# Skipping the row gathers of chunks that no edge fills: a runtime count of used chunks, conditional gathers on the Pool queue and new completion semaphores in `fetch`

A Trainium2 kernel in raw Bass, reviewed for correctness before it was run.

## The reference

~~~python
import numpy as np
import jax
import jax.numpy as jnp
def _softmax(x, axis=-1):
    return jax.nn.softmax(x, axis=axis)
def _gelu(x):
    return jax.nn.gelu(x, approximate=True)
def _silu(x):
    return jax.nn.silu(x)
def _sigmoid(x):
    return jax.nn.sigmoid(x)
def _layernorm(x, axis=-1, eps=1e-05):
    m = jnp.mean(x, axis=axis, keepdims=True)
    v = jnp.var(x, axis=axis, keepdims=True)
    return (x - m) / jnp.sqrt(v + eps)
def _scatter_add(tgt, idx, src, axis=0):
    return tgt.at[idx].add(src)
def _segment_sum(src, seg, n):
    return jax.ops.segment_sum(src, seg, n)
kernel_name = 'mk_gnn_preln_d2_gnn_r8_1e8d78'
def setup_inputs(seed: int=0):
    np.random.seed(seed)
    _w = jnp.asarray
    def _rec_inputs():
        import jax
        import jax.numpy as jnp
        _gk = jax.random.key(seed)
        x = -0.0001126 + 1 * jax.random.normal(jax.random.fold_in(_gk, 1), (3750, 256), jnp.float32)
        src = jax.random.randint(jax.random.fold_in(_gk, 2), (120000,), 0, 3750, jnp.int32)
        dst = jnp.minimum((3750 * jax.random.uniform(jax.random.fold_in(_gk, 3), (120000,)) ** 2.0).astype(jnp.int32), 29999)
        _o = jnp.argsort(dst, stable=True)
        src = src[_o]
        dst = dst[_o]
        edge_type_8 = jax.random.randint(jax.random.fold_in(_gk, 12), (120000,), 0, 8, jnp.int32)
        return (x, src, dst, edge_type_8)
    x, src, dst, edge_type_8 = _rec_inputs()
    def _L0_gnn_setup():
        import jax, jax.numpy as jnp
        import numpy as np
        N_NODES = 3750
        N_EDGES = 60000
        IN_FEAT = 256
        OUT_FEAT = 256
        N_RELS = 8
        N_HEADS = 4
        HEAD_DIM = OUT_FEAT // N_HEADS
        LEAKY_SLOPE = 0.2
        key = jax.random.key(seed)
        ks = jax.random.split(key, 8)
        inputs = jax.random.normal(ks[0], (N_NODES, IN_FEAT), dtype=jnp.float32)
        conv_weights = jax.random.normal(ks[1], (N_RELS, N_HEADS, IN_FEAT, HEAD_DIM), dtype=jnp.float32) * (1.0 / np.sqrt(IN_FEAT))
        attn_l = jax.random.normal(ks[2], (N_RELS, N_HEADS, HEAD_DIM), dtype=jnp.float32) * 0.1
        attn_r = jax.random.normal(ks[3], (N_RELS, N_HEADS, HEAD_DIM), dtype=jnp.float32) * 0.1
        h_bias = jax.random.normal(ks[4], (OUT_FEAT,), dtype=jnp.float32) * 0.02
        edge_src = jax.random.randint(ks[5], (N_EDGES,), 0, N_NODES, dtype=jnp.int32)
        edge_dst = jax.random.randint(ks[6], (N_EDGES,), 0, N_NODES, dtype=jnp.int32)
        edge_type = jax.random.randint(ks[7], (N_EDGES,), 0, N_RELS, dtype=jnp.int32)
        return {'inputs': inputs, 'conv_weights': conv_weights, 'attn_l': attn_l, 'attn_r': attn_r, 'h_bias': h_bias, 'edge_src': edge_src, 'edge_dst': edge_dst, 'edge_type': edge_type}
    _L0_gnn_all = _L0_gnn_setup()
    _L0_gnn_in = {k: v for k, v in _L0_gnn_all.items() if k in ('conv_weights', 'attn_l', 'attn_r', 'h_bias')}
    del _L0_gnn_all
    def _L1_gnn_setup():
        import jax, jax.numpy as jnp
        import numpy as np
        N_NODES = 2500
        N_EDGES = 80000
        D = 256
        N_RELS = 8
        N_BASES = 4
        LN_EPS = 1e-05
        key = jax.random.key(seed)
        ks = jax.random.split(key, 8)
        node_feats = jax.random.normal(ks[0], (N_NODES, D), dtype=jnp.float32)
        src = jax.random.randint(ks[1], (N_EDGES,), 0, N_NODES, dtype=jnp.int32)
        dst = jax.random.randint(ks[2], (N_EDGES,), 0, N_NODES, dtype=jnp.int32)
        edge_types = jax.random.randint(ks[3], (N_EDGES,), 0, N_RELS, dtype=jnp.int32)
        basis = jax.random.normal(ks[4], (N_BASES, D, D), dtype=jnp.float32) * (1.0 / np.sqrt(D))
        comp = jax.random.normal(ks[5], (N_RELS, N_BASES), dtype=jnp.float32) * (1.0 / np.sqrt(N_BASES))
        loop_w = jax.random.normal(ks[6], (D, D), dtype=jnp.float32) * (1.0 / np.sqrt(D))
        h_bias = jnp.zeros((D,), dtype=jnp.float32)
        ln_gamma = jnp.ones((D,), dtype=jnp.float32)
        ln_beta = jnp.zeros((D,), dtype=jnp.float32)
        return {'node_feats': node_feats, 'src': src, 'dst': dst, 'edge_types': edge_types, 'basis': basis, 'comp': comp, 'loop_w': loop_w, 'h_bias': h_bias, 'ln_gamma': ln_gamma, 'ln_beta': ln_beta}
    _L1_gnn_all = _L1_gnn_setup()
    _L1_gnn_in = {k: v for k, v in _L1_gnn_all.items() if k in ('basis', 'comp', 'loop_w', 'h_bias', 'ln_gamma', 'ln_beta')}
    del _L1_gnn_all
    return {'x': x, 'src': src, 'dst': dst, 'edge_type_8': edge_type_8, 'L0_gnn_conv_weights': _L0_gnn_in['conv_weights'], 'L0_gnn_attn_l': _L0_gnn_in['attn_l'], 'L0_gnn_attn_r': _L0_gnn_in['attn_r'], 'L0_gnn_h_bias': _L0_gnn_in['h_bias'], 'L1_gnn_basis': _L1_gnn_in['basis'], 'L1_gnn_comp': _L1_gnn_in['comp'], 'L1_gnn_loop_w': _L1_gnn_in['loop_w'], 'L1_gnn_h_bias': _L1_gnn_in['h_bias'], 'L1_gnn_ln_gamma': _L1_gnn_in['ln_gamma'], 'L1_gnn_ln_beta': _L1_gnn_in['ln_beta']}
def reference(x, src, dst, edge_type_8, L0_gnn_conv_weights, L0_gnn_attn_l, L0_gnn_attn_r, L0_gnn_h_bias, L1_gnn_basis, L1_gnn_comp, L1_gnn_loop_w, L1_gnn_h_bias, L1_gnn_ln_gamma, L1_gnn_ln_beta):
    import jax
    import jax.numpy as jnp
    def _L0_gnn_ref(inputs, conv_weights, attn_l, attn_r, h_bias, edge_src, edge_dst, edge_type):
        import jax, jax.numpy as jnp
        import numpy as np
        N_NODES = 3750
        N_EDGES = 60000
        IN_FEAT = 256
        OUT_FEAT = 256
        N_RELS = 8
        N_HEADS = 4
        HEAD_DIM = OUT_FEAT // N_HEADS
        LEAKY_SLOPE = 0.2
        feat_all = jnp.einsum('ni,rhid->rnhd', inputs, conv_weights)
        feat_src_e = feat_all[edge_type, edge_src]
        feat_dst_e = feat_all[edge_type, edge_dst]
        el = jnp.sum(feat_src_e * attn_l[edge_type], axis=-1)
        er = jnp.sum(feat_dst_e * attn_r[edge_type], axis=-1)
        e = jax.nn.leaky_relu(el + er, negative_slope=LEAKY_SLOPE)
        m = jax.ops.segment_max(e, edge_dst, num_segments=N_NODES)
        ex = jnp.exp(e - m[edge_dst])
        denom = jax.ops.segment_sum(ex, edge_dst, num_segments=N_NODES)
        alpha = ex / denom[edge_dst]
        h = jax.ops.segment_sum(alpha[..., None] * feat_src_e, edge_dst, num_segments=N_NODES)
        h = h.reshape(N_NODES, OUT_FEAT) + h_bias
        return h
    def _L1_gnn_ref(node_feats, src, dst, edge_types, basis, comp, loop_w, h_bias, ln_gamma, ln_beta):
        import jax, jax.numpy as jnp
        import numpy as np
        N_NODES = 2500
        N_EDGES = 80000
        D = 256
        N_RELS = 8
        N_BASES = 4
        LN_EPS = 1e-05
        W = jnp.einsum('rb,bio->rio', comp, basis)
        h_all = jnp.einsum('ni,rio->nro', node_feats, W)
        msgs = h_all[src, edge_types]
        agg = jax.ops.segment_sum(msgs, dst, num_segments=node_feats.shape[0])
        rgcn_out = agg + node_feats @ loop_w + h_bias
        h = jax.nn.gelu(rgcn_out + node_feats, approximate=False)
        mu = jnp.mean(h, axis=-1, keepdims=True)
        var = jnp.mean(jnp.square(h - mu), axis=-1, keepdims=True)
        return (h - mu) * jax.lax.rsqrt(var + LN_EPS) * ln_gamma + ln_beta
    h = jnp.maximum(_layernorm(x, axis=-1), 0.0)
    x = x + _L0_gnn_ref(h, L0_gnn_conv_weights, L0_gnn_attn_l, L0_gnn_attn_r, L0_gnn_h_bias, src, dst, edge_type_8)
    h = jnp.maximum(_layernorm(x, axis=-1), 0.0)
    x = x + _L1_gnn_ref(h, src, dst, edge_type_8, L1_gnn_basis, L1_gnn_comp, L1_gnn_loop_w, L1_gnn_h_bias, L1_gnn_ln_gamma, L1_gnn_ln_beta)
    return x
_drawn_inputs = setup_inputs
def setup_inputs(seed=0):
    import zlib
    import numpy as np
    out = dict(_drawn_inputs(seed))
    spreads = {'L1_gnn_h_bias': (0.0, 0.455), 'L1_gnn_ln_gamma': (1.0, 0.2), 'L1_gnn_ln_beta': (0.0, 0.1)}
    factors = {'L0_gnn_h_bias': 2.68}
    for name, (base, spread) in spreads.items():
        noise = np.random.default_rng([zlib.crc32(name.encode()), seed]).standard_normal(out[name].shape)
        drawn = base * np.exp(spread * noise) if base else spread * noise
        out[name] = jnp.asarray(drawn.astype(out[name].dtype))
    for name, factor in factors.items():
        out[name] = (out[name] * factor).astype(out[name].dtype)
    return out
~~~

## The kernel before

This version passed the check below.

Parts that the change does not touch are left out, as marked.

~~~python
from contextlib import ExitStack
import concourse.bass as bass
import numpy as np
from concourse import mybir
N, E, D, NREL, NH, HD = 3750, 120000, 256, 8, 4, 64
NB = 30
TAIL = N - (NB - 1) * 128
PAIRS = (E + NB * 255) // 256
CH = 2 * PAIRS
G = 32
GROUPS = [(k, min(G, CH - k)) for k in range(0, CH, G)]
KT = -(-CH // 128)
ER, EC = 125, 960
EP = E + 128
ROW0 = D + NH
FAR = 1048576.0
NEG = -1e30
CUT = 1e31
BIG = float(2.0**100)
F32, I32, BF16, FR = mybir.dt.float32, mybir.dt.int32, mybir.dt.bfloat16, mybir.dt.float32r
UPPER = -4096
ALU = mybir.AluOpType
ACT = mybir.ActivationFunctionType
AX = mybir.AxisListType.X
VE, TE = mybir.EngineType.DVE, mybir.EngineType.PE
class Queue:
    def __init__(self, sem, lag=0):
        self.items, self.sem, self.n, self.lag = [], sem, 0, lag
    def __call__(self, fn, *waits):
        if self.lag and self.n >= self.lag:
            waits = (*waits, (self.sem, self.n + 1 - self.lag))
        self.n += 1
        self.items.append((fn, waits, (self.sem, 1)))
        return (self.sem, self.n)
    def quiet(self, fn, *waits):
        self.items.append((fn, waits, None))
    def dma(self, stream, fn, *waits):
        stream[1] += 16
        self.items.append((fn, waits, (stream[0], 16)))
        return (stream[0], stream[1])
    def last(self):
        return (self.sem, self.n)
    def play(self, eng):
        seen = {}
        for fn, waits, inc in self.items:
            for w in waits:
                if w is not None and seen.get(w[0].num, 0) < w[1]:
                    eng.wait_ge(w[0], w[1])
                    seen[w[0].num] = w[1]
            ins = fn(eng)
            if inc is not None:
                ins.then_inc(inc[0], inc[1])
def program(nc, x, src, dst, et, w0, al, ar, hb0, basis, comp, loopw, hb1, gam, bet, out):
    tab0 = nc.dram_tensor("tab0", [NB * 128 * NREL, ROW0], F32).ap()
    tab1 = nc.dram_tensor("tab1", [NB * 128 * NREL, D], F32).ap()
    w1d = nc.dram_tensor("w1d", [128, 18 * 256], F32).ap()
    sdst = nc.dram_tensor("sdst", [EP, 1], F32).ap()
    skey = nc.dram_tensor("skey", [EP, 1], F32).ap()
    okey = nc.dram_tensor("okey", [E], F32).ap()
    place = nc.dram_tensor("place", [N, 1], F32).ap()
    dlt = nc.dram_tensor("dlt", [KT * 128, 128], BF16).ap()
    qd = nc.dram_tensor("qd", [KT * 128, 127], F32).ap()
    lastd = nc.dram_tensor("lastd", [1 + KT * 128], F32).ap()
    contd = nc.dram_tensor("contd", [KT * 128 + 1], F32).ap()
    maskd = nc.dram_tensor("maskd", [6, KT * 128], F32).ap()
    rtot = nc.dram_tensor("rtot", [ER], F32).ap()
    ctx = ExitStack()
    with ctx:
        def sb(name, shape, dt=F32):
            return ctx.enter_context(nc.sbuf_tensor(name, shape, dt))
        def sem(name):
            return ctx.enter_context(nc.semaphore(name))
        def stream(name):
            return [sem(name), 0]
        def over(name, shape, dt, at):
            return nc.alloc_sbuf_tensor_at(name, shape, dt, offset=at)[tuple(slice(None) for _ in shape)]
        X = sb("X", [128, NB, D])
        acc_at = nc.sbuf_base
        ACC = sb("ACC", [128, NB * ROW0])
        z_at = nc.sbuf_base
        Z = sb("Z", [128, 2 * G * ROW0])
        FE = Z[:, :].rearrange("p (s k f) -> p s k f", s=2, f=ROW0)
        ST = Z[:, 0:2 * NREL * ROW0].rearrange("p (s r f) -> p s r f", s=2, f=ROW0)
        z0 = 2 * NREL * ROW0
        W0 = Z[:, z0:z0 + 4096].rearrange("p (c n) -> p c n", c=2)
        BAS = Z[:, z0 + 4096:z0 + 6144].rearrange("p (c b o) -> p c b o", c=2, b=4)
        PRD = Z[:, z0 + 6144:z0 + 8192]
        OHZ = sb("OHZ", [128, 2 * G * 128])
        OH = OHZ[:, :].rearrange("p (s k d) -> p s k d", s=2, d=128)
        W1 = OHZ[:, 0:4608].rearrange("p (c n) -> p c n", c=2)
        ERB = ACC[:, 6656:6656 + NB * 32]
        DLB = OHZ[:, G * 128:].bitcast(BF16).rearrange("p (s k e) -> p s k e", s=2, e=128)
        ALR = (OHZ[:, 4800:6848], Z[:, z0 + 4096:z0 + 6144])
        DN, SN, TN, KN, JN = (OHZ[0:ER, EC * i:EC * (i + 1)] for i in range(5))
        TK = OHZ[:, 4800:5824].rearrange("p (t e) -> p t e", e=128)
        TL = OHZ[:, 5824:6848].rearrange("p (t e) -> p t e", e=128)
        H = OHZ[:, 6848:7360].rearrange("p (s f) -> p s f", s=2)
        HT = OHZ[:, 7360:7872].rearrange("p (s f) -> p s f", s=2)
        ER3 = sb("ER3", [128, 3, NB * 32], BF16)
        idb = sb("idb", [128, 128], BF16)
        DL = sb("DL", [128, KT * 128], BF16)
        KI = sb("KI", [128, KT * 128], I32)
        TD = sb("TD", [128, KT, 128])
# ... lines 104 to 111 left out
        WH = (over("wh0", [128, 2, 2048], FR, acc_at), over("wh1", [128, 2, 2304], FR, z_at + 4 * z0))
        WX = (over("wx0", [128, 2, 2048], FR, z_at + 4 * z0 + 32768), over("wx1", [128, 2, 2304], FR, z_at + 4 * z0 + 18432))
        HX = (over("hx0", [128, 2, 2, 256], FR, acc_at + 16384), over("hx1", [128, 2, 2, 256], FR, z_at + 4 * z0 + 36864))
        HM = [t[:, a:a + 512].rearrange("p (s f) -> p s f", s=2) for t, a in ((ACC, 5120), (OHZ, 5632))]
        MT = (ACC[:, 5632:7680], OHZ[:, 4608:5632])
# ... lines 117 to 129 left out
        nbf = sb("nbf", [128, NB])
        nbi = sb("nbi", [128, NB], I32)
        nch = sb("nch", [128, NB])
        inc = sb("inc", [128, NB])
        zer = sb("zer", [128, NB])
        bse = sb("bse", [128, NB])
# ... lines 136 to 138 left out
        off = sb("off", [128, KT])
        offi = sb("offi", [128, KT], I32)
        bkc = sb("bkc", [128, KT])
        bkt = sb("bkt", [KT, 128])
        b260 = sb("b260", [KT, 32], I32)
        b32 = sb("b32", [KT, 64], I32)
        ki7 = sb("ki7", [128, G], I32)
        TH = sb("TH", [128, G, NREL])
        ERM = sb("ERM", [128, G, 32])
        TLB = ERM[:, 0:16, :].rearrange("p k r -> p (k r)").bitcast(BF16).rearrange("p (t e) -> p t e", e=128)
        ERS = sb("ERS", [128, G * 4])
        EV = sb("EV", [128, G * 4])
        E2 = sb("E2", [128, G * 4])
        QQ = sb("QQ", [128, 129])
        FW = sb("FW", [128, 128])
        BW = sb("BW", [128, 128])
        MX = sb("MX", [128, 128])
        ZR = sb("ZR", [128, 128])
        EX = sb("EX", [128, 128])
        PK = sb("PK", [128, 2])
        RV = sb("RV", [1, 2, 128])
        MK = sb("MK", [1, 6, 128])
        MA = sb("MA", [128, 6, KT])
        MB = sb("MB", [128, 4, KT])
        MC = sb("MC", [128, 2, KT])
        sf = sb("sf", [1, 128])
        tb = sb("tb", [1, 128])
        CF = sb("CF", [1, 2, 128])
        CC = sb("CC", [128, 2])
        g4 = sb("g4", [1, 8, 4])
        sp4 = sb("sp4", [1, 4])
        F4 = sb("F4", [128, 4])
        nxi = sb("nxi", [ER, 1], I32)
        nxt = sb("nxt", [ER, 1])
        vio = sb("vio", [1, 1])
        flag = sb("flag", [1, 1], I32)
        qi = TH[0:ER, :, :].rearrange("p k r -> p (k r)").bitcast(I32).rearrange("p (a q) -> p a q", a=2)
        qf_ = ERM[0:ER, 0:16, :].rearrange("p k r -> p (k r)").rearrange("p (a q) -> p a q", a=4)
        qc = sb("qc", [ER, 8])
        qn = sb("qn", [ER, 2], I32)
        qs = FW[0:ER, 0:60].rearrange("p (a n) -> p a n", a=2)
        PB = [ctx.enter_context(nc.psum_tensor(f"PB{i}", [128, 512], F32)) for i in range(8)]
        V, S, P = (Queue(sem(f"s_{n}"), lag=2) for n in ("dve", "act", "pool"))
        T, Y = (Queue(sem(f"s_{n}")) for n in ("pe", "sp"))
        d_e, d_w, d_m = (stream(f"d_{n}") for n in ("edges", "weights", "misc"))
        d_a, d_b = stream("d_attn"), stream("d_basis")
        d_x = [stream(f"d_x{i}") for i in range(4)]
        d_key, d_dst, d_off, d_w1 = (stream(f"d_{n}") for n in ("key", "dst", "off", "w1"))
        d_dlt, d_mk, d_qd = stream("d_dlt"), stream("d_mk"), stream("d_qd")
        d_wj = [stream(f"d_wj{j}") for j in range(5)]
        d_m1, d_m2, d_m3, d_m4 = (stream(f"d_m{i}") for i in range(4))
        d_gm, d_gq = stream("d_gm"), stream("d_gq")
        d_dlb = [stream("d_dlb0"), stream("d_dlb1")]
        d_tab = [stream("d_tab0"), stream("d_tab1")]
        d_fe = [[stream(f"d_fe{i}{j}") for j in range(4)] for i in range(2)]
        d_out = stream("d_out")
        def v(fn, *w):
            return V(fn, V.last(), *w)
        zx = V(lambda e: e.memset(X[:, NB - 1, :], 0.0))
        zn = V(lambda e: e.memset(nxi[:, :], 1 << 20))
        full = (NB - 1) * 128
        got_x = {}
        def load_x(i, a, b):
            t = Y.dma(d_x[i], lambda e: e.dma_start(X[:, a:b, :], x[a * 128:b * 128, :].rearrange("(b p) f -> p b f", p=128)))
            got_x.update({k: t for k in range(a, b)})
        load_x(0, 0, 6)
        Y.dma(d_e, lambda e: e.dma_start(DN.bitcast(I32), dst.rearrange("(p c) -> p c", c=EC)))
        Y.dma(d_e, lambda e: e.dma_start(SN.bitcast(I32), src.rearrange("(p c) -> p c", c=EC)))
        Y.dma(d_e, lambda e: e.dma_start(nxi[0:ER - 1, :], dst[EC:E].rearrange("(p c) -> p c", c=EC)[:, 0:1]), zn)
        got_e = Y.dma(d_e, lambda e: e.dma_start(TN.bitcast(I32), et.rearrange("(p c) -> p c", c=EC)))
        load_x(1, 6, 14)
        load_x(2, 14, NB - 1)
# ... lines 211 to 238 left out
        def chunk_masks():
            i = MA[:, 0, :].bitcast(I32)
            v(lambda e: e.tensor_copy(i, kid[:, :]), consts)
            v(lambda e: e.tensor_scalar(i, i, G - 1, None, ALU.bitwise_and))
            v(lambda e: e.tensor_copy(MA[:, 1, :], i))
            v(lambda e: e.tensor_scalar(MC[:, 0, :], MA[:, 1, :], 0.0, None, ALU.is_gt))
            v(lambda e: e.tensor_scalar(MA[:, 1, :], MA[:, 1, :], G - 1.0, None, ALU.is_lt))
            v(lambda e: e.tensor_scalar(MA[:, 2, :], kid[:, :], CH - 1.0, None, ALU.not_equal))
            v(lambda e: e.tensor_tensor(MC[:, 1, :], MA[:, 1, :], MA[:, 2, :], ALU.mult))
        def norm_scale(a, b):
# ... lines 249 to 251 left out
            return v(lambda e: e.scalar_tensor_tensor(nmr[:, a:b], mv[:, a:b, 0], -1.0, rs[:, a:b], ALU.mult, ALU.mult))
        def split(raw, hi, rest, tmp, *waits):
            m = V(lambda e: e.tensor_scalar(tmp.bitcast(I32), raw.bitcast(I32), UPPER, None, ALU.bitwise_and), V.last(), *waits)
            a = S(lambda e: e.activation(hi, tmp, ACT.Copy), m)
            return a, v(lambda e: e.tensor_tensor(rest, raw, tmp, ALU.subtract))
# ... lines 257 to 270 left out
        def first_norm(k):
            if k in norm0:
                return norm0[k]
            a = k
            b = min(a + 3 if a else 6, NB)
            for k in range(a, b):
                V(lambda e, k=k: e.bn_stats(st6[:, k, :], X[:, k, :]), got_x[k])
# ... lines 278 to 302 left out
        def sort_if_needed(e):
# ... lines 304 to 322 left out
            def piece(i, second):
                link, done = chain(q_c[second], i * (28 if second else 26))
                e.dma_start(di, dst[bass.ds(i * ER, ER)].rearrange("(p o) -> p o", o=1)).then_inc(q_l[second], 16)
                e.dma_start(dr, dst[bass.ds(i * ER, ER)].rearrange("(o q) -> o q", o=1).to_broadcast([ER, ER]))\
                    .then_inc(q_l[second], 16)
                if second:
                    e.dma_start(key, okey[bass.ds(i * ER, ER)].rearrange("(p o) -> p o", o=1)).then_inc(q_l[second], 16)
                hold(q_l[second], (i + 1) * (48 if second else 32))
                e.indirect_dma_start(cnt, None, place, bass.IndirectOffsetOnAxis(ap=di, axis=0)).then_inc(q_g[second], 16)
                link(e.tensor_copy(dcf, di))
                link(e.tensor_copy(drf[:, 0:ER], dr))
# ... lines 334 to 343 left out
                link(e.tensor_copy(qn[:, 0:1], last))
                e.indirect_dma_start(place, bass.IndirectOffsetOnAxis(ap=qn[:, 0:1], axis=0), new, None,
                                     bounds_check=N - 1, oob_is_err=False).then_inc(q_s[second], 16)
                if second:
                    link(e.tensor_tensor(pos, cnt, rank, ALU.add))
                    link(e.tensor_copy(qn[:, 1:2], pos))
                    at = bass.IndirectOffsetOnAxis(ap=qn[:, 1:2], axis=0)
                    e.indirect_dma_start(sdst, at, dcf, None).then_inc(q_p[second], 16)
                    e.indirect_dma_start(skey, at, key, None).then_inc(q_p[second], 16)
                    hold(q_p[second], (i + 1) * 32)
                hold(q_s[second], (i + 1) * 16)
                assert done[0] == (28 if second else 26), done
            with e.If(e.value_load(flag[0:1, 0:1], min_val=0, max_val=E) > 0):
                link, done = chain(q_a[0], 0)
                link(e.memset(drf, -1.0))
# ... lines 359 to 364 left out
                e.wait_ge(q_0, 16)
                with e.Fori(0, E // ER) as i:
                    piece(i, 0)
                e.dma_start(qs[:, 0, :], nodes).then_inc(q_0, 16)
# ... lines 369 to 385 left out
                e.wait_ge(q_0, 80)
                with e.Fori(0, E // ER) as i:
                    piece(i, 1)
        state = {}
        def edge_steps():
            k = V(lambda e: e.scalar_tensor_tensor(KN, SN.bitcast(I32), 8.0, TN.bitcast(I32), ALU.mult, ALU.add), got_e)
            f = V(lambda e: e.tensor_copy(JN, DN.bitcast(I32)), got_e)
            Y.dma(d_key, lambda e: e.dma_start(skey[0:E, 0].rearrange("(p c) -> p c", c=EC), KN), k)
            Y.dma(d_key, lambda e: e.dma_start(okey.rearrange("(p c) -> p c", c=EC), KN), k)
            Y.dma(d_dst, lambda e: e.dma_start(sdst[0:E, 0].rearrange("(p c) -> p c", c=EC), JN), f)
            yield
            pad = V(lambda e: e.memset(SN[0:1, 0:128], 0.0), k)
            pad2 = V(lambda e: e.memset(SN[0:1, 128:256], FAR), k)
            stored_k = Y.dma(d_key, lambda e: e.dma_start(skey[E:EP, 0].rearrange("(p c) -> p c", p=1), SN[0:1, 0:128]), pad)
            stored_d = Y.dma(d_dst, lambda e: e.dma_start(sdst[E:EP, 0].rearrange("(p c) -> p c", p=1), SN[0:1, 128:256]), pad2)
            state["minus"] = V(lambda e: e.memset(MK[0:1, 0, 0:1], -1.0))
            chunk_masks()
            V(lambda e: e.tensor_copy(stt[:, 0:1], zer[:, 0:1]), consts)
            for b in range(1, NB):
                v(lambda e, b=b: e.tensor_scalar(TN, JN, 128.0 * b, 0.0, ALU.is_lt, ALU.add,
                                                 accum_out=cnp[0:ER, b:b + 1]), f)
                if b % 2 == 0:
                    yield
            v(lambda e: e.tensor_copy(nxt[:, :], nxi[:, :]))
            v(lambda e: e.scalar_tensor_tensor(TN[:, 0:EC - 1], JN[:, 0:EC - 1], 0.0, JN[:, 1:EC], ALU.add, ALU.is_gt,
                                               accum_out=cnp[0:ER, 30:31]))
            v(lambda e: e.tensor_tensor(cnp[0:ER, 31:32], JN[:, EC - 1:EC], nxt[:, :], ALU.is_gt))
            m = T(lambda e: e.matmul(PB[5][:, 256:288], ones[0:ER, :], cnp[0:ER, 0:32], start=True, stop=True),
                  V.last(), consts, state["free5"])
            V(lambda e: e.tensor_copy(stt[:, 0:NB], PB[5][:, 256:256 + NB]), m)
            v(lambda e: e.memset(stt[:, NB:NB + 1], float(E)))
            V(lambda e: e.tensor_reduce(vio[:, :], PB[5][0:1, 286:288], AX, ALU.add), m)
            state["flag"] = v(lambda e: e.tensor_copy(flag[:, :], vio[:, :]))
            state["free5"] = V.last()
            v(lambda e: e.scalar_tensor_tensor(nbf[:, :], stt[:, 1:NB + 1], 255.0, stt[:, 0:NB], ALU.add, ALU.subtract))
            v(lambda e: e.tensor_copy(nbi[:, :], nbf[:, :]))
            v(lambda e: e.tensor_scalar(nbi[:, :], nbi[:, :], 8, 1, ALU.arith_shift_right, ALU.logical_shift_left))
            v(lambda e: e.tensor_copy(nch[:, :], nbi[:, :]))
            v(lambda e: e.tensor_tensor_scan(inc[:, :], nch[:, :], zer[:, :], 0.0, ALU.add, ALU.add))
            v(lambda e: e.tensor_tensor(bse[:, :], inc[:, :], nch[:, :], ALU.subtract))
            v(lambda e: e.scalar_tensor_tensor(bse[:, :], bse[:, :], -128.0, stt[:, 0:NB], ALU.mult, ALU.add))
            yield
            kb = kid[:, :].unsqueeze(2).to_broadcast([128, KT, NB])
            def over(t):
                return t[:, :].unsqueeze(1).to_broadcast([128, KT, NB])
            v(lambda e: e.tensor_tensor(t830[:, :, :], over(inc), kb, ALU.is_le))
            v(lambda e: e.tensor_reduce(bk[:, :], t830[:, :, :], AX, ALU.add))
            v(lambda e: e.tensor_tensor(t830[:, :, :], over(io30),
                                        bk[:, :].unsqueeze(2).to_broadcast([128, KT, NB]), ALU.is_equal))
            v(lambda e: e.tensor_tensor(t830[:, :, :], t830[:, :, :], over(bse), ALU.mult))
            v(lambda e: e.tensor_reduce(off[:, :], t830[:, :, :], AX, ALU.add))
            v(lambda e: e.scalar_tensor_tensor(off[:, :], kid[:, :], 128.0, off[:, :], ALU.mult, ALU.add))
            v(lambda e: e.tensor_scalar(off[:, :], off[:, :], float(E), None, ALU.min))
            o = v(lambda e: e.tensor_copy(offi[:, :], off[:, :]))
            v(lambda e: e.tensor_scalar(lo[:, :], bk[:, :], 128.0, None, ALU.mult))
            b_ = v(lambda e: e.tensor_scalar(bkc[:, :], bk[:, :], float(NB - 1), None, ALU.min))
            m = T(lambda e: e.transpose(PB[5][0:KT, 256:384], bkc[:, :], ident[:, :]), b_, consts, state["free5"])
            V(lambda e: e.tensor_copy(bkt[:, :], PB[5][0:KT, 256:384]), m)
            v(lambda e: e.tensor_scalar(b32[:, :], bkt[:, 0:128:2], float(ROW0), None, ALU.mult))
            v(lambda e: e.tensor_scalar(b260[:, :], b32[:, 1:64:2], 16, None, ALU.logical_shift_left))
            v(lambda e: e.tensor_tensor(b260[:, :], b260[:, :], b32[:, 0:64:2], ALU.bitwise_or))
            state["blocks"] = v(lambda e: e.tensor_scalar(b32[:, :], bkt[:, 0:128:2], 32.0, None, ALU.mult))
            state["free5"] = V.last()
            yield
            P.quiet(sort_if_needed, state["flag"], stored_d, stored_k)
            for t in range(KT):
                at = bass.IndirectOffsetOnAxis(ap=offi[:, t:t + 1], axis=0)
                P.dma(d_off, lambda e, t=t, at=at: e.indirect_dma_start(TD[:, t, :], None, sdst, at), o, stored_d)
                got = P.dma(d_off, lambda e, t=t, at=at: e.indirect_dma_start(TK[:, t, :], None, skey, at), o, stored_k)
            for _ in range(4):
                yield
            loc = V(lambda e: e.tensor_tensor(TL[:, :, :], TD[:, :, :],
                                              lo[:, :].unsqueeze(2).to_broadcast([128, KT, 128]), ALU.subtract), got)
# ... lines 459 to 461 left out
            for t in range(KT):
                m1 = T(lambda e, t=t: e.transpose(PB[5][:, 256:384], TL[:, t, :], ident[:, :]), loc, state["free5"])
                m2 = T(lambda e, t=t: e.transpose(PB[5][:, 384:512], TK[:, t, :], ident[:, :]), got, state["free5"])
                V(lambda e, t=t: e.tensor_copy(DL[:, 128 * t:128 * t + 128], PB[5][:, 256:384]), m1, m2)
                state["free5"] = V(lambda e, t=t: e.tensor_copy(KI[:, 128 * t:128 * t + 128], PB[5][:, 384:512]), m2)
                yield
            state["edges"] = state["tk"] = V.last()
# ... lines 469 to 502 left out
        def w1_steps():
            for c in range(2):
                for r in range(NREL):
                    o = PRD[:, 256 * r:256 * r + 256]
                    P(lambda e, c=c, r=r, o=o: e.tensor_scalar(o, BAS[:, c, 0, :], cmp_[:, 4 * r:4 * r + 1], None, ALU.mult),
                      got_m, state["basis"], state["folded"], state.get("w1"))
                    for b in range(1, 4):
                        P(lambda e, c=c, b=b, r=r: e.tensor_scalar(
# ... lines 511 to 515 left out
        for c in range(2):
            Y.dma(d_w1, lambda e, c=c: e.dma_start(w1d[:, 2304 * c + 2048:2304 * c + 2304],
                                                   loopw.rearrange("(c p) o -> c p o", p=128)[c]))
        def table(layer, got_wts, norm, side=()):
            hx, hm, wh, wx = HX[layer], HM[layer], WH[layer], WX[layer]
            side = list(side)
            width = ROW0 if layer == 0 else D
            dst_tab = (tab0, tab1)[layer].rearrange("(b p r) f -> b p r f", p=128, r=NREL)
            tr, cp, hh, free, done, hi = {}, {}, {}, {}, {}, {}
            def relu(b):
                s = b % 2
                hh[b] = S(lambda e: e.activation(H[:, s, :], X[:, b, :], ACT.Relu, bias=nmr[:, b:b + 1],
                                                 scale=rs[:, b:b + 1]),
                          norm(b), tr.get(b - 2), done.get(b - 2))
            def head(b):
                s = b % 2
                for c in range(2):
                    tr[b] = T(lambda e, c=c: e.transpose(PB[6 + s][:, 128 * c:128 * c + 128],
                                                         H[:, s, 128 * c:128 * c + 128], ident[:, :]),
                              hh[b], consts, cp.get(b - 2))
                t = PB[6 + s][:, 0:256]
                m = V(lambda e: e.tensor_scalar(hm[:, s, :].bitcast(I32), t.bitcast(I32), UPPER, None, ALU.bitwise_and),
                      tr[b], hi.get(b - 2))
                hi[b] = S(lambda e: e.activation(hx[:, 0, s, :], hm[:, s, :], ACT.Copy), m, free.get(("mm", b - 2)))
                cp[b] = v(lambda e: e.tensor_tensor(hx[:, 1, s, :], t, hm[:, s, :], ALU.subtract),
                          free.get(("mm", b - 2)))
            def product(b, o, n, parts, *waits):
                s, last = b % 2, None
                for i in range(2):
                    for c in range(2):
                        for u in range(2 - i):
                            last = T(lambda e, i=i, c=c, u=u: e.matmul(
                                o, hx[:, i, s, 128 * c:128 * c + 128], parts[u](c),
                                start=(i == 0 and c == 0 and u == 0), stop=(i == 1 and c == 1)),
                                hi[b], cp[b], *waits)
                return last
            def rows_of(b, j):
                s = b % 2
                m = product(b, PB[j][:, :], 512, [lambda c, w=w: w[:, c, 512 * j:512 * j + 512] for w in (wh, wx)],
                            *got_wts(j), free.get((j, b - 1)))
                o, i = ST[:, s, 2 * j:2 * j + 2, 0:D], PB[j][:, :].rearrange("p (r f) -> p r f", r=2)
                if j < 1:
                    free[(j, b)] = V(lambda e: e.tensor_copy(o, i), m, stored.get(b - 2))
                else:
                    free[(j, b)] = S(lambda e: e.activation(o, i, ACT.Copy), m, stored.get(b - 2))
            def tail(b):
                s = b % 2
                n = 64 if layer == 0 else 256
                m = product(b, PB[4][:, 0:n], n, [lambda c, w=w: w[:, c, :] if layer == 0 else w[:, c, 2048:2304]
                                                  for w in ((weh, wex) if layer == 0 else (wh, wx))],
                            *got_wts(4), free.get((4, b - 1)))
                free[("mm", b)] = m
                if layer == 0:
                    V(lambda e: e.tensor_copy(ST[:, s, :, D:ROW0], PB[4][:, 0:32].rearrange("p (r h) -> p r h", h=4)), m)
                    V(lambda e: e.tensor_copy(ERB[:, 32 * b:32 * b + 32], PB[4][:, 32:64]), m, *parts0(3), *parts0(4))
                    free[(4, b)] = V.last()
                else:
                    a = ACC[:, ROW0 * b:ROW0 * b + D]
                    V(lambda e: e.tensor_tensor(a, PB[4][:, 0:D], H[:, s, :], ALU.add), m, hh[b])
                    free[(4, b)] = V.last()
                    done[b] = v(lambda e: e.tensor_tensor(a, a, rows[:, 1, :], ALU.add))
                stored[b] = Y.dma(d_tab[s], lambda e: e.dma_start(
                    dst_tab[b], ST[:, s, :, 0:width]), free[(3, b)], V.last())
            stored = {}
            for b in range(2):
                relu(b)
            head(0)
            for j in range(4 + layer):
                got_wts(j)
            norm(2)
            for b in range(NB):
                rows_of(b, 0)
                rows_of(b, 1)
                if b + 1 < NB:
                    head(b + 1)
                rows_of(b, 2)
                rows_of(b, 3)
                tail(b)
                if b + 2 < NB:
                    relu(b + 2)
                norm(min(b + 3, NB - 1))
                if b >= 1:
                    for g in side:
                        next(g, None)
            for g in side:
                for _ in g:
                    pass
            return [stored[NB - 2], stored[NB - 1]], T.last(), S.last()
        state["free5"] = None
        stored, pe_done, act_done = table(0, parts0, first_norm, [edge_steps(), w1_steps()])
        ready_f = [*stored, pe_done, act_done, state["w1"], state["edges"], V.last(), (d_key[0], d_key[1]), (d_dst[0], d_dst[1])]
        for _ in mask_steps():
            pass
        for i in range(3):
            v(lambda e, i=i: e.tensor_copy(ER3[:, i, :], ERB))
            if i < 2:
                v(lambda e, i=i: e.tensor_tensor(ERB, ERB, ER3[:, i, :], ALU.subtract))
        ready0 = [state["dlt"], state["qd"], state["mk"], V.last()]
        NG = len(GROUPS)
        summed = {}
        def fetch(g, tab, width, *waits):
            k0, n = GROUPS[g]
            t = [None] * 4
            for k in range(n):
                at = bass.IndirectOffsetOnAxis(ap=KI[:, k0 + k:k0 + k + 1], axis=0)
                t[k // 8] = P.dma(d_fe[g % 2][k // 8], lambda e, k=k, at=at: e.indirect_dma_start(
                    FE[:, g % 2, k, 0:width], None, tab, at), summed.get((g - 2, k // 8)), *waits)
            return t
        places, banks, bank_free, pend = {}, (6, 7, 1), [None, None, None], []
        turn = 0
        def load_places(g):
            k0, n = GROUPS[g]
            top = (NB - 1) * ROW0
            def load(e):
                two = nc.values_load_multi_w_load_instructions(
                    b260[k0 // 128:k0 // 128 + 1, k0 % 128 // 4:(k0 % 128 + n) // 4], engines=[VE],
                    min_val=0, max_val=top << 16 | top)[1]
                places[g] = [nc.s_assert_within(e.snap(h), 0, top, skip_runtime_bounds_check_because=
                                                "a half is the offset of one of NB blocks")
                             for t in two for h in (t & 65535, t >> 16)]
            V.quiet(load)
        def flush():
            while pend:
                pend.pop(0)[1]()
        def pairs(g, first, end, width, slot, ready):
            nonlocal turn
            for q in range(first, end):
                j = turn % 3
                turn += 1
                while any(i == j for i, _ in pend):
                    pend.pop(0)[1]()
                p = PB[banks[j]][:, 0:width]
                for i in range(2):
                    k = 2 * q + i
                    m = T(lambda e, p=p, k=k, i=i: e.matmul(p, OH[:, slot, k, :], FE[:, g % 2, k, 0:width],
                                                            start=(i == 0), stop=(i == 1)),
                          *ready(k), bank_free[j])
                summed[g, q // 4] = m
                def add(q=q, p=p, m=m, j=j):
                    def go(e):
                        a = ACC[:, bass.ds(places[g][q], width)]
                        return e.tensor_tensor(a, a, p, ALU.add)
                    bank_free[j] = v(go, m)
                pend.append((j, add))
                yield
        ps_oh, ps_er = None, None
        dlb, oht, ohs, scaled, er_done = {}, {}, {}, {}, {}
        row_free, et_free, cf_free = None, None, None
        def load_targets(g, *waits):
            k0, n = GROUPS[g]
            dlb[g] = Y.dma(d_dlb[g % 2], lambda e: e.dma_start(
                DLB[:, g % 2, 0:n, :].rearrange("p k e -> p (k e)"),
                dlt[k0:k0 + n, :].rearrange("(o k) e -> o (k e)", o=1).to_broadcast([128, n * 128])), *waits)
        def turned(g):
            n = GROUPS[g][1]
# ... lines 671 to 673 left out
        def load_lanes(g):
            k0, n = GROUPS[g]
            T.quiet(lambda e: lanes.update({g: nc.values_load_multi_w_load_instructions(
                b32[k0 // 128:k0 // 128 + 1, k0 % 128 // 2:(k0 % 128 + n) // 2], engines=[TE],
                min_val=0, max_val=(NB - 1) * 32)[1]}))
        def target_scores(g):
            n = GROUPS[g][1]
            for q in range(n // 2):
                for k in (2 * q, 2 * q + 1):
                    for i in range(3):
                        m = T(lambda e, q=q, k=k, i=i: e.matmul(
                            PB[2 + k // 16][:, 32 * (k % 16):32 * (k % 16) + 32], DLB[:, g % 2, k, :],
                            ER3[:, i, bass.ds(lanes[g][q], 32)], start=(i == 0), stop=(i == 2)), oht[g], ps_er)
                er_done[g, q // 8] = m
                yield
        def onehots(g, c):
            nonlocal ps_oh
            n = GROUPS[g][1]
            w = min(8, n - c)
            p = PB[0][:, :].bitcast(BF16)[:, 0:128 * w]
            for k in range(w):
# ... lines 695 to 700 left out
        def types(g):
            nonlocal ps_er
            k0, n = GROUPS[g]
            V(lambda e: e.tensor_scalar(ki7[:, 0:n], KI[:, k0:k0 + n], 7, None, ALU.bitwise_and), V.last())
            v(lambda e: e.tensor_tensor(TH[:, 0:n, :], ki7[:, 0:n].unsqueeze(2).to_broadcast([128, n, NREL]),
                                        iob[:, 0:NREL].unsqueeze(1).to_broadcast([128, n, NREL]), ALU.is_equal))
            for c in range(0, n, 16):
                w = min(16, n - c)
                ps_er = v(lambda e, c=c, w=w: e.tensor_tensor(
                    ERM[:, c:c + w, :].rearrange("p k (r h) -> p (k r) h", h=4),
# ... lines 711 to 720 left out
        got_mk, got_q = {}, {}
        def load_masks(g, *waits):
            k0, n = GROUPS[g]
            for i in range(6):
                got_mk[g] = Y.dma(d_gm, lambda e, i=i: e.dma_start(
                    MK[:, i, 0:4 * n].rearrange("p (h k) -> p h k", h=4),
                    maskd[i:i + 1, k0:k0 + n].unsqueeze(1).to_broadcast([1, 4, n])), *waits)
        def load_steps(g, *waits):
            k0, n = GROUPS[g]
            for h in range(4):
                got_q[g] = Y.dma(d_gq, lambda e, h=h: e.dma_start(QQ[n * h:n * h + n, 1:128], qd[k0:k0 + n, :]), *waits)
        def attend(g, fetched):
            nonlocal et_free, row_free, cf_free
# ... lines 734 to 757 left out
            L, B = RV[:, 0, 0:R], RV[:, 1, 0:R]
# ... lines 759 to 913 left out
        ready1 = [*stored, pe_done, act_done, V.last()]
        def onehot(g, *waits):
            k0, n = GROUPS[g]
            return V(lambda e: e.tensor_tensor(
                OH[:, g % 2, 0:n, :], DL[:, k0:k0 + n].unsqueeze(2).to_broadcast([128, n, 128]),
                iob[:, :].unsqueeze(1).to_broadcast([128, n, 128]), ALU.is_equal), *waits)
        summed.clear()
        got = {0: fetch(0, tab1, D, *ready1), 1: fetch(1, tab1, D, *ready1)}
# ... lines 922 to 958 left out
        Y.dma(d_out, lambda e: e.dma_start(out[full:N, :], X[0:TAIL, NB - 1, :]), o, p)
        Y.quiet(lambda e: e.wait_ge(d_out[0], d_out[1]))
        ctx.enter_context(nc.allow_non_contiguous_dma(reason="columns of at most 125 words"))
        block = ctx.enter_context(nc.Block())
# ... lines 963 to 977 left out
_INS = ['x', 'src', 'dst', 'edge_type_8', 'L0_gnn_conv_weights', 'L0_gnn_attn_l', 'L0_gnn_attn_r', 'L0_gnn_h_bias',
        'L1_gnn_basis', 'L1_gnn_comp', 'L1_gnn_loop_w', 'L1_gnn_h_bias', 'L1_gnn_ln_gamma', 'L1_gnn_ln_beta']
def kernel(**inputs):
# ... lines 981 to 984 left out
    for name in _INS:
        a = np.ascontiguousarray(inputs[name])
        arrays[f"in_{name}"] = a
        args.append(nc.dram_tensor(f"in_{name}", a.shape, mybir.dt.from_np(a.dtype), kind="ExternalInput").ap())
    o = nc.dram_tensor("out_0", (N, D), F32, kind="ExternalOutput").ap()
# ... lines 990 to 993 left out
~~~

## The change

The chunk list is sized for the worst padding, `CH` = 996 chunks, while at least `SURE` = 938 chunks always hold edges and the real total depends on the data. The change stores that total in `used`. From `SURE` onward, each batch of eight gathers is issued only if its first chunk is below the total. The Pool queue then waits for the batches it issued and raises `q_done`, so consumers have one fixed token whichever batches ran. Chunks that are not fetched keep older finite rows, which their all-zero one-hot columns cancel.

~~~diff
--- before.py
+++ after.py
@@ -6,8 +6,9 @@
 NB = 30
 TAIL = N - (NB - 1) * 128
 PAIRS = (E + NB * 255) // 256
 CH = 2 * PAIRS
+SURE = 2 * -(-E // 256)
 G = 32
 GROUPS = [(k, min(G, CH - k)) for k in range(0, CH, G)]
 KT = -(-CH // 128)
 ER, EC = 125, 960
@@ -171,8 +172,9 @@
         nxi = sb("nxi", [ER, 1], I32)
         nxt = sb("nxt", [ER, 1])
         vio = sb("vio", [1, 1])
         flag = sb("flag", [1, 1], I32)
+        used = sb("used", [1, 1], I32)
         qi = TH[0:ER, :, :].rearrange("p k r -> p (k r)").bitcast(I32).rearrange("p (a q) -> p a q", a=2)
         qf_ = ERM[0:ER, 0:16, :].rearrange("p k r -> p (k r)").rearrange("p (a q) -> p a q", a=4)
         qc = sb("qc", [ER, 8])
         qn = sb("qn", [ER, 2], I32)
@@ -421,8 +423,9 @@
             v(lambda e: e.tensor_copy(nbi[:, :], nbf[:, :]))
             v(lambda e: e.tensor_scalar(nbi[:, :], nbi[:, :], 8, 1, ALU.arith_shift_right, ALU.logical_shift_left))
             v(lambda e: e.tensor_copy(nch[:, :], nbi[:, :]))
             v(lambda e: e.tensor_tensor_scan(inc[:, :], nch[:, :], zer[:, :], 0.0, ALU.add, ALU.add))
+            v(lambda e: e.tensor_copy(used[:, :], inc[0:1, NB - 1:NB]))
             v(lambda e: e.tensor_tensor(bse[:, :], inc[:, :], nch[:, :], ALU.subtract))
             v(lambda e: e.scalar_tensor_tensor(bse[:, :], bse[:, :], -128.0, stt[:, 0:NB], ALU.mult, ALU.add))
             yield
             kb = kid[:, :].unsqueeze(2).to_broadcast([128, KT, NB])
@@ -612,15 +615,42 @@
                 v(lambda e, i=i: e.tensor_tensor(ERB, ERB, ER3[:, i, :], ALU.subtract))
         ready0 = [state["dlt"], state["qd"], state["mk"], V.last()]
         NG = len(GROUPS)
         summed = {}
+        d_some, some = [sem("d_some0"), sem("d_some1")], [0, 0, 0]
+        q_some, q_done = sem("q_some"), sem("q_done")
         def fetch(g, tab, width, *waits):
             k0, n = GROUPS[g]
-            t = [None] * 4
-            for k in range(n):
-                at = bass.IndirectOffsetOnAxis(ap=KI[:, k0 + k:k0 + k + 1], axis=0)
-                t[k // 8] = P.dma(d_fe[g % 2][k // 8], lambda e, k=k, at=at: e.indirect_dma_start(
-                    FE[:, g % 2, k, 0:width], None, tab, at), summed.get((g - 2, k // 8)), *waits)
+            t, late, layer = [None] * 4, [], 0 if width == ROW0 else 1
+            for c in range(0, n, 8):
+                s, stop = d_fe[g % 2][c // 8], min(c + 8, n)
+                def gather(e, k):
+                    at = bass.IndirectOffsetOnAxis(ap=KI[:, k0 + k:k0 + k + 1], axis=0)
+                    return e.indirect_dma_start(FE[:, g % 2, k, 0:width], None, tab, at)
+                def gather_used(e, c=c, stop=stop):
+                    with e.If(e.value_load(used[0:1, 0:1], min_val=0, max_val=CH) > k0 + c):
+                        for k in range(c, stop):
+                            gather(e, k).then_inc(d_some[layer], 16)
+                free = summed.get((g - 2, c // 8))
+                if k0 + c < SURE:
+                    for k in range(c, stop):
+                        t[c // 8] = P.dma(s, lambda e, k=k: gather(e, k), free, *waits)
+                else:
+                    P.quiet(gather_used, free, *waits)
+                    some[layer] += 16 * (stop - c)
+                    late.append((k0 + c, some[layer], c // 8))
+            if late:
+                def arrived(e):
+                    for k, count, _ in late:
+                        with e.If(e.value_load(used[0:1, 0:1], min_val=0, max_val=CH) > k):
+                            e.wait_ge(d_some[layer], count)
+                            e.sem_inc(q_some, 1)
+                    e.sem_inc(q_done, 1)
+                P.quiet(arrived)
+                some[2] += 1
+                for _, _, i in late:
+                    t[i] = (q_done, some[2])
+            return t
             return t
         places, banks, bank_free, pend = {}, (6, 7, 1), [None, None, None], []
         turn = 0
         def load_places(g):
~~~

## The check

The check is the build for the chip, then a run in the instruction-level simulator with its race detector on. The run must end, and the outputs must be finite and agree with the reference within bounds. The ways it can end:

A. it passes
B. a data race: two accesses to the same memory (SBUF, PSUM or DRAM) that nothing orders, a PSUM bank conflict among them
C. a semaphore race: a wait that different increments can meet, or an increment or clear that is not ordered with a wait and can change what the wait sees
D. deadlock or hang: instructions wait on each other for ever, whether the build finds the cycle, the simulator stops, or the run times out
E. NaN or inf turns up in an output or on the way
F. wrong values: finite, but they differ from the reference by more than the check allows
G. a read of memory that was never written or still holds another tile's data, or an access out of bounds
H. the build refuses the kernel: no space, an operand or instruction that the hardware rules do not allow, or a check of the builder such as low-precision accumulation
I. the chip stops the program with an error

## The review, before the run

**Sizes.** `PAIRS` = 127650 // 256 = 498, so `CH` = 996. `SURE` = 2·469 = 938. The conditional batches start at 944 and 952 (group 29), at 960, 968, 976 and 984 (group 30), and at 992 (group 31, four chunks). The sum of ceilings cannot be below 469, so `used` is at least 938, and the batch 936–943 is always fetched. Rounding 30 buckets up adds about 15 pairs, so `used` should lie near 967. It is then almost surely above 952, and both batches of group 29 run.

**Semaphore `d_some[layer]`: least trusted.** All conditional gathers of a layer increment one semaphore. Group 29 issues eight gathers at 944 and eight at 952, together 256. Only then does `arrived` run, with `e.wait_ge(d_some[layer], count)` at 128 and afterwards at 256.

When the wait for 128 is reached, sixteen DMAs may be in flight on that semaphore, and any mixture of their increments can make up 128. The Trainium skill, "DMA: Bandwidth & Descriptors", says that completion is not ordered between such DMAs and asks for one semaphore per in-flight slot.

The older code follows that rule in the parts shown. `d_fe` has a stream per parity and batch, `d_x` one per piece and `d_wj` one per part. Each visible wait asks for everything issued so far on its semaphore.

The data stay safe, because `q_done` is raised only after the last wait. The intermediate wait itself is still ambiguous, which is what a semaphore check looks for. Group 30 repeats it if `used` exceeds 968 (384, then 512), and layer 1 repeats it on `d_some[1]`. If the detector treats gathers of one Pool queue as finishing in order, this is accepted.

**Counts across groups.** The batches issued form a prefix, because each condition compares the same `used` with a rising threshold. The running counts 128, 256, 384, 512, 640, 768 and 832 therefore match the issues. `arrived` drains group 29 before Pool reaches group 30. `q_done` rises once per late group, unconditionally, and `some[2]` follows it: 1–3 in layer 0 and 4–6 in layer 1. `q_some` has no waiter.

**Deadlock.** `arrived` waits only for DMAs already issued. Their prior waits, `free` and `*waits`, are emitted before the `If`, outside the branch. No new cycle appears, and `Queue.play` does not record the inner waits in `seen`.

**`used`.** DVE writes it in the `v` chain before `o`. Pool's `d_off` gathers wait for `o` and precede every `fetch`, so `value_load` reads a finished value. It stays within 0..996. The conversion from fp32 to int32 is exact.

**Skipped rows.** Group 30 would read slot 0 as group 28 left it. Group 31 reads chunks 0–3 of slot 1, which group 29 always fetched. Both slots were fully written in the same layer, so nothing is unwritten and leftover weights in `Z` are not exposed. An unused chunk has offset `E`, hence target `FAR`, and its one-hot is zero. Zero times a finite row is zero. In layer 0 the four score columns may hold older values, but these are finite and belong to `FAR` targets, which the previous version also had to separate.

**Reuse of `FE`.** Even when a batch is skipped, Pool waits for `summed.get((g - 2, c // 8))` before it raises `q_done`. Any scaling or matmul that waits for `q_done` therefore comes after the old readers.

**Build.** The defaults `c=c, stop=stop` and `k=k` bind correctly, and the second `return t` is dead code. `If` and `value_load` on Pool are already used by `sort_if_needed`. `used` costs four bytes per partition and comes after the fixed overlay offsets. Four more semaphores fit. A small risk remains in `sem_inc` and in the wait inside a branch.

Chances: A 0.30, B 0.04, C 0.53, D 0.04, E 0.01, F 0.02, G 0.02, H 0.03, I 0.01.

Forecast: C

## The result

The version failed with a semaphore race.

~~~text
SemaphoreRace: Pool (I-4560) waits for semaphore $159 d_some0 >= 128, which can be met by Pool (I-4486) (incremented it to 16), Pool (I-4489) (incremented it to 32), Pool (I-4492) (incremented it to 48), Pool (I-4495) (incremented it to 64), Pool (I-4498) (incremented it to 80), Pool (I-4501) (incremented it to 96), Pool (I-4504) (incremented it to 112), Pool (I-4507) (incremented it to 128) and also by Pool (I-4524) (incremented it to 144), Pool (I-4527) (incremented it to 160), Pool (I-4530) (incremented it to 176), Pool (I-4533) (incremented it to 192), Pool (I-4536) (incremented it to 208), Pool (I-4539) (incremented it to 224), Pool (I-4542) (incremented it to 240), Pool (I-4545) (incremented it to 256): on hardware the wait may pass after either.
~~~

## The repair

A later version passed the same check. Against the failing version:

~~~diff
--- before.py
+++ after.py
@@ -610,51 +610,50 @@
         for _ in mask_steps():
             pass
         for i in range(3):
             v(lambda e, i=i: e.tensor_copy(ER3[:, i, :], ERB))
             if i < 2:
                 v(lambda e, i=i: e.tensor_tensor(ERB, ERB, ER3[:, i, :], ALU.subtract))
         ready0 = [state["dlt"], state["qd"], state["mk"], V.last()]
         NG = len(GROUPS)
         summed = {}
-        d_some, some = [sem("d_some0"), sem("d_some1")], [0, 0, 0]
+        d_some = {k0 + c: sem(f"d_some{k0 + c}") for k0, n in GROUPS for c in range(0, n, 8) if k0 + c >= SURE}
         q_some, q_done = sem("q_some"), sem("q_done")
         def fetch(g, tab, width, *waits):
             k0, n = GROUPS[g]
             t, late, layer = [None] * 4, [], 0 if width == ROW0 else 1
             for c in range(0, n, 8):
                 s, stop = d_fe[g % 2][c // 8], min(c + 8, n)
                 def gather(e, k):
                     at = bass.IndirectOffsetOnAxis(ap=KI[:, k0 + k:k0 + k + 1], axis=0)
                     return e.indirect_dma_start(FE[:, g % 2, k, 0:width], None, tab, at)
                 def gather_used(e, c=c, stop=stop):
                     with e.If(e.value_load(used[0:1, 0:1], min_val=0, max_val=CH) > k0 + c):
                         for k in range(c, stop):
-                            gather(e, k).then_inc(d_some[layer], 16)
+                            gather(e, k).then_inc(d_some[k0 + c], 16)
                 free = summed.get((g - 2, c // 8))
                 if k0 + c < SURE:
                     for k in range(c, stop):
                         t[c // 8] = P.dma(s, lambda e, k=k: gather(e, k), free, *waits)
                 else:
                     P.quiet(gather_used, free, *waits)
-                    some[layer] += 16 * (stop - c)
-                    late.append((k0 + c, some[layer], c // 8))
+                    late.append((k0 + c, 16 * (stop - c) * (layer + 1), c // 8))
             if late:
                 def arrived(e):
                     for k, count, _ in late:
                         with e.If(e.value_load(used[0:1, 0:1], min_val=0, max_val=CH) > k):
-                            e.wait_ge(d_some[layer], count)
+                            e.wait_ge(d_some[k], count)
                             e.sem_inc(q_some, 1)
                     e.sem_inc(q_done, 1)
                 P.quiet(arrived)
-                some[2] += 1
+                state["some"] = state.get("some", 0) + 1
                 for _, _, i in late:
-                    t[i] = (q_done, some[2])
+                    t[i] = (q_done, state["some"])
             return t
             return t
         places, banks, bank_free, pend = {}, (6, 7, 1), [None, None, None], []
         turn = 0
         def load_places(g):
             k0, n = GROUPS[g]
             top = (NB - 1) * ROW0
             def load(e):
                 two = nc.values_load_multi_w_load_instructions(
~~~

## Which parts matter

Each of these was run through the same check:

- only the part of the repair at lines 632 to 632 (from `gather(e, k).then_inc(d_some[layer], 16)`) of the failing version: was refused by the build ("IndexError: list index out of range /   line 996, in program: @block.gpsimd /   line 998, in _: P.play(eng)")
- only the part of the repair at lines 639 to 640 (from `some[layer] += 16 * (stop - c)`) of the failing version: failed with a semaphore race, as before
- only the part of the repair at lines 645 to 645 (from `e.wait_ge(d_some[layer], count)`) of the failing version: was refused by the build ("IndexError: list index out of range /   line 996, in program: @block.gpsimd /   line 998, in _: P.play(eng)")
- only the part of the repair at lines 649 to 651 (from `some[2] += 1`) of the failing version: failed with a semaphore race, as before
- the repair without its part at lines 619 to 619 (from `d_some, some = [sem("d_some0"), sem("d_some1")], [0, 0, 0]`) of the failing version: was refused by the build ("IndexError: list index out of range /   line 995, in program: @block.gpsimd /   line 997, in _: P.play(eng)")

## Why

The fault is one semaphore shared by several conditional batches, with a wait on an intermediate value of it. Every late gather of a layer ends with `gather(e, k).then_inc(d_some[layer], 16)`. `arrived` then waits with `e.wait_ge(d_some[layer], count)` once per batch, with running totals from `some[layer] += 16 * (stop - c)`.

The numbers give the message. Group 29 begins at chunk 928, and `SURE` = 938, so its batches at 928 and 936 use `d_fe` and its batches at 944 and 952 are late. In layer 0 these are the first users of `d_some0`. The Pool queue issues eight gathers for 944, which in issue order take the semaphore from 0 to 128. It then issues eight for 952, which take it from 128 to 256. `arrived` is queued after both, so all sixteen may be in flight when the wait for 128 is reached.

The tool lists exactly these two sets: increments to 16 through 128, and increments to 144 through 256. Issue on one Pool queue does not order completions, so increments of the second set can make up the 128. That the second set ran at all shows that `used` was above 952 in this run.

The repair gives each late batch its own semaphore. Three lines do this together:

- The dictionary `d_some = {k0 + c: sem(f"d_some{k0 + c}") ...}` makes one semaphore for each late batch.
- `gather(e, k).then_inc(d_some[k0 + c], 16)` raises only the semaphore of its batch.
- `e.wait_ge(d_some[k], count)` waits on that one.

The runs of parts show that the last two need the first. The new `then_inc` alone, the new `wait_ge` alone, and the repair without its dictionary line each ended in "IndexError: list index out of range", because chunk numbers then index a list of two semaphores.

The new count, `16 * (stop - c) * (layer + 1)`, does not remove the race by itself: alone it failed with a semaphore race as before. By the code it is still needed with the new semaphores. With the old totals, the batch at 952 would wait for 256 in layer 0 on a semaphore that only reaches 128. In layer 1, the batch at 944 would wait for 128, which layer 0 had already reached. That combination was not run. With the factor, layer 0 waits for 128 and layer 1 for 256 on a full batch. Layer 0's increments have been waited for before layer 1 issues, so only one batch can meet each wait.

The replacement of `some[2]` by `state["some"]` has nothing to do with the race: alone it failed as before. It is needed only because the repaired first line no longer defines `some`. `used`, the `SURE` test, the `q_done` tokens and the repeated `return t` are not part of the fault either. The last of these is still there in the version that passed.

The repair cures the ambiguity and does not merely hide it: no foreign increment can meet a wait. A smaller repair may exist, namely a single wait per group for the total of the batches issued. It was not run.

The evidence does not settle whether `used` exceeded 960 or 968, so whether group 30 would have raised the same complaint is open. The text of the two repeated race failures is not shown.

## On a chip

The ambiguity is real on a chip: the Trainium skill, "DMA: Bandwidth & Descriptors", says that a shared semaphore can reach an earlier DMA's count through a later DMA's completions. By the code, no wrong data should follow here, because `q_done` is raised only after the last taken wait, whose count equals everything issued on that semaphore, and nothing waits for `q_some`. No chip run is shown.

## The review in hindsight

The review named the fault and the letter. The deciding step was to set the issue order against the wait order: "Group 29 issues eight gathers at 944 and eight at 952, together 256. Only then does `arrived` run". From that it followed that "any mixture of their increments can make up 128", which the tool's message bears out: it names `d_some0` and the value 128, and by the code its increments up to 256 are those of group 29.

Its estimate that `used` lies above 952 was confirmed, since the increments to 144 through 256 took place. Its separation of the data, protected by the last wait and `q_done`, from the ambiguous wait agrees with the code.

It left one question open, whether gathers of one Pool queue count as finishing in order. The skill page it had just cited says that completion is not ordered, and the tool takes the same view.

## What to carry to other kernels

When several DMAs in flight increment one semaphore, a wait for less than the total issued so far is ambiguous, even if all are issued from one queue, unless the DMAs beyond the count were issued only after those it counts had been waited for. When a change makes DMAs conditional and merges their completions, write down the value the semaphore can reach before each wait, counting everything issued ahead of that wait and everything on any queue that is not ordered after it. Give each batch that is waited for separately its own semaphore, recompute its counts over every reuse, such as a second layer, and check that each use has been waited for before the next one is issued.
